# A change to a kernel

A Trainium2 kernel in Tile for eight cores. Each change is traced through the code before it is run; then its result is given, and at the end why.

## The inputs

From the reference program:

~~~python
kernel_name = 'mk_seq_postln_d1_jaxref_r8_e930ce'
~~~

The reference program's inputs, by name, type and shape, before any split over the cores:

~~~text
L0_attn_hidden_states: bfloat16 [32, 256, 128]
L0_attn_x_proj_mu: bfloat16 [128]
L0_attn_xl_w1: bfloat16 [32, 128]
L0_attn_xl_w2: bfloat16 [160, 32]
L0_attn_xl_b2: bfloat16 [160]
L0_attn_x_out_w: bfloat16 [128, 160]
L0_attn_x_bias: bfloat16 [5, 128]
L0_attn_r_w: bfloat16 [64, 128]
L0_attn_w_w1: bfloat16 [64, 128]
L0_attn_w_w2: bfloat16 [64, 64]
L0_attn_w_b: bfloat16 [64]
L0_attn_k_w: bfloat16 [64, 128]
L0_attn_v_w: bfloat16 [128, 128]
L0_attn_g_w: bfloat16 [128, 128]
L0_attn_bonus: bfloat16 [4, 16]
L0_attn_gn_weight: bfloat16 [128]
L0_attn_gn_bias: bfloat16 [128]
L0_attn_o_w: bfloat16 [128, 128]
L0_ffn_router_w: bfloat16 [128, 16]
L0_ffn_expert_bias: bfloat16 [16]
L0_ffn_shared_w1: bfloat16 [1, 128, 512]
L0_ffn_shared_b1: bfloat16 [1, 512]
L0_ffn_shared_w2: bfloat16 [1, 512, 128]
L0_ffn_shared_b2: bfloat16 [1, 128]
L0_ffn_routed_w1: bfloat16 [16, 128, 512]
L0_ffn_routed_b1: bfloat16 [16, 512]
L0_ffn_routed_w2: bfloat16 [16, 512, 128]
L0_ffn_routed_b2: bfloat16 [16, 128]
~~~

## The kernel

This version passes the check below. Parts that the changes do not touch are left out, as marked.

~~~python
import numpy as np
import concourse.bass as bass
from concourse import mybir
from concourse.libnrt import PhysicalAddress, get_dma_mask_from_physical, logical_to_physical_core_id
ACT = mybir.ActivationFunctionType
OP = mybir.AluOpType
F32 = mybir.dt.float32
BF = mybir.dt.bfloat16
I32 = mybir.dt.int32
AXL = mybir.AxisListType.X
NE = 16
D = 5
NS = NE + D
def input_shard_spec():
    return {"L0_attn_hidden_states": (("core_a", "core_b", "hbm"), None, None)}
def kernel(tc, ins, outs):
    nc = tc.nc
    A = {k.replace("L0_attn_", "a_").replace("L0_ffn_", "f_"): v for k, v in ins.items()}
    out = outs[0]
    V, S, T, P = nc.vector, nc.scalar, nc.tensor, nc.gpsimd
    from contextlib import ExitStack
    with ExitStack() as es:
        const = es.enter_context(tc.sbuf_pool(name="const", bufs=1))
        wk1 = es.enter_context(tc.sbuf_pool(name="wk1", bufs=1))
# ... lines 25 to 29 left out
        cur = [0]
        def bank(name):
            return psum.tile([128, 512], F32, name=name, tag=f"bank{cur[0]}")
        def bankb(name):
            return psum.tile([128, 1024], BF, name=name, tag=f"bank{cur[0]}")
# ... lines 35 to 54 left out
        tab["ones"] = np.ones((128, 128))
        tab["cst"] = np.broadcast_to(480.0 - 32.0 * np.arange(16)[None, :], (128, 16))
        tab["dg"] = np.broadcast_to(np.eye(16).reshape(1, -1), (128, 256))
        off, cols = {}, 0
        for k_, v_ in tab.items():
# ... lines 60 to 62 left out
        cdram = nc.inline_tensor(cdat, name="ctab")
        idram = nc.inline_tensor(np.broadcast_to(np.arange(512)[None, :], (128, 512)).astype(np.float16).copy(), name="itab")
        xt = const.tile([128, 8, 128], BF, name="xt")
        ct = const.tile([128, cols], BF, name="ct")
        cid = const.tile([128, 128], BF, name="cid")
        wn_a = const.tile([128, 128], BF, name="wn_a")
        wn_l = const.tile([32, 128], BF, name="wn_l")
        wn_w = const.tile([64, 128], BF, name="wn_w")
        wn_c = const.tile([128, 160], BF, name="wn_c")
        wn_d = const.tile([128, 32], BF, name="wn_d")
        wn_e = const.tile([32, 32], BF, name="wn_e")
        w2n = const.tile([64, 64], BF, name="w2n")
        wn_v = const.tile([128, 128], BF, name="wn_v")
        wn_g = const.tile([128, 128], BF, name="wn_g")
        wn_o = const.tile([128, 128], BF, name="wn_o")
        vr = const.tile([8, 128], BF, name="vr")
        vs = const.tile([8, 128], BF, name="vs")
        vb1 = const.tile([68, 128], BF, name="vb1")
        rw = const.tile([128, NE], BF, name="rw")
        b2r = const.tile([NE + 1, 128], BF, name="b2r")
        w1 = const.tile([128, NE + 1, 512], BF, name="w1")
        w2 = const.tile([128, NE + 1, 4, 128], BF, name="w2")
        every = const.tile([128, 8, 1024], BF, name="every")
        V.memset(vr[:], 0.0)
        V.memset(vs[:], 0.0)
        xv = A["a_hidden_states"].rearrange("b (h p) c -> p (b h) c", p=128)
        SP = nc.sync
        SP.dma_start(out=xt[:, 0:4, :], in_=xv[:, 0:4, :])
        S.dma_start(out=cid[:], in_=cdram[:, 0:128])
        SP.dma_start(out=wn_l[:], in_=A["a_xl_w1"][:, :])
        S.dma_start(out=vr[0:1, :], in_=A["a_x_proj_mu"][:].unsqueeze(0))
        P.dma_start(out=vr[1:6, :], in_=A["a_x_bias"][:, :])
        SP.dma_start(out=wn_d[:], in_=A["a_xl_w2"][0:128, :])
        S.dma_start(out=vr[6:7, :], in_=A["a_xl_b2"][0:128].unsqueeze(0))
        SP.dma_start(out=wn_e[:], in_=A["a_xl_w2"][128:160, :])
        S.dma_start(out=vr[7:8, 0:32], in_=A["a_xl_b2"][128:160].unsqueeze(0))
        SP.dma_start(out=xt[:, 4:8, :], in_=xv[:, 4:8, :])
        P.dma_start(out=vs[2:3, :], in_=A["a_gn_weight"][:].unsqueeze(0))
        P.dma_start(out=vs[3:4, :], in_=A["a_gn_bias"][:].unsqueeze(0))
        P.dma_start(out=vs[4:5, 0:NE], in_=A["f_expert_bias"][:].unsqueeze(0))
        SP.dma_start(out=wn_c[:], in_=A["a_x_out_w"][:, :])
        S.dma_start(out=vs[0:1, :].rearrange("p (b k) -> p b k", b=2), in_=A["a_w_b"][:].unsqueeze(0).unsqueeze(0).broadcast_to([1, 2, 64]))
        S.dma_start(out=vs[1:2, :].rearrange("p (b k) -> p b k", b=2), in_=A["a_bonus"].rearrange("h k -> (h k)").unsqueeze(0).unsqueeze(0).broadcast_to([1, 2, 64]))
        SP.dma_start(out=wn_w[:], in_=A["a_w_w1"][:, :])
        SP.dma_start(out=w2n[:], in_=A["a_w_w2"][:, :])
        SP.dma_start(out=wn_a[0:64, :], in_=A["a_r_w"][:, :])
        SP.dma_start(out=wn_a[64:128, :], in_=A["a_k_w"][:, :])
        SP.dma_start(out=wn_v[:], in_=A["a_v_w"][:, :])
        SP.dma_start(out=ct[:], in_=cdram[:, :])
        SP.dma_start(out=wn_g[:], in_=A["a_g_w"][:, :])
        SP.dma_start(out=wn_o[:], in_=A["a_o_w"][:, :])
        SP.dma_start(out=rw[:], in_=A["f_router_w"][:, :])
        SP.dma_start(out=b2r[0:NE, :], in_=A["f_routed_b2"][:, :])
        SP.dma_start(out=b2r[NE : NE + 1, :], in_=A["f_shared_b2"][:, :])
        SP.dma_start(out=vb1[0:64, :], in_=A["f_routed_b1"].rearrange("e (k p) -> (e k) p", p=128))
        SP.dma_start(out=vb1[64:68, :], in_=A["f_shared_b1"].rearrange("e (k p) -> (e k) p", p=128))
        SP.dma_start(out=w1[:, NE, :], in_=A["f_shared_w1"][0])
        SP.dma_start(out=w2[:, NE], in_=A["f_shared_w2"][0].rearrange("(k p) c -> p k c", p=128))
        for q in range(4):
            SP.dma_start(out=w1[:, 4 * q : 4 * q + 4, :], in_=A["f_routed_w1"][4 * q : 4 * q + 4].rearrange("e c f -> c e f"))
            SP.dma_start(
                out=w2[:, 4 * q : 4 * q + 4],
                in_=A["f_routed_w2"][4 * q : 4 * q + 4].rearrange("e (k p) c -> p e k c", p=128),
            )
        F16 = mybir.dt.float16
        iot = const.tile([128, 512], F16, name="iot")
        SP.dma_start(out=iot[:], in_=idram[:, :])
        ident = cid
        def ctv(k_):
            o_, n_ = off[k_]
            return ct[:, o_ : o_ + n_]
        hmb = ctv("hmb")
        mhalf = const.tile([128, 8], F32, name="mhalf")
        P.memset(mhalf[:], -0.5)
        zer = const.tile([128, 256], F32, name="zer")
        P.memset(zer[:], 0.0)
        warm = const.tile([128, 256], BF, name="warm")
        V.memset(warm[:], 0.0)
        wps = bank("ps_warm")
        with tc.high_priority(offset=-100000):
            for _ in range(26):
                T.matmul(wps[:, 0:256], lhsT=warm[:, 0:128], rhs=warm[:], start=True, stop=True, skip_group_check=True)
        def transposed(src, rows, cols_, name):
            ps = bankb("ps_" + name)
            T.transpose(out=ps[0:cols_, 0:rows], in_=src, identity=ident[0:rows, 0:rows])
            return ps
        xl1 = const.tile([128, 2, 32], BF, name="xl1")
        vec = const.tile([128, 8], F32, name="vec")
        ves = const.tile([128, 8], F32, name="ves")
        xl2 = const.tile([32, 160], BF, name="xl2")
        xo = const.tile([128, 128], BF, name="xo")
        xo4 = const.tile([32, 128], BF, name="xo4")
        wb = const.tile([128, 64], BF, name="wb")
        ww2 = const.tile([64, 64], BF, name="ww2")
        wrk = const.tile([128, 128], BF, name="wrk")
        hm = const.tile([128, 4], F32, name="hm")
        wv = const.tile([128, 128], BF, name="wv")
        wg = const.tile([128, 128], BF, name="wg")
        wo = const.tile([128, 128], BF, name="wo")
        gbc = const.tile([128, 256], BF, name="gbc")
        ebc = const.tile([128, NE], F32, name="ebc")
        iota16 = const.tile([128, NE], F32, name="iota16")
        vb = const.tile([128, 68], F32, name="vb")
        vb2 = const.tile([128, NE + 1, 8], F32, name="vb2")
        xna = const.tile([128, 8, 128], BF, name="xna")
        xTa = const.tile([128, 1024], BF, name="xTa")
        mifa = const.tile([128, 8, 2], F32, name="mifa")
        wtsa = const.tile([128, 8, 2], F32, name="wtsa")
        oh = const.tile([128, 8, 2, NE], BF, name="oh")
        mm = const.tile([128, 8, NE], BF, name="mm")
        cb = const.tile([128, 8, NE + 1], BF, name="cb")
        comb = const.tile([128, 8, NE + 1], F32, name="comb")
        cT = const.tile([NE + 1, 1024], BF, name="cT")
        b2s = const.tile([NE + 1, 128], BF, name="b2s")
        rk = const.tile([128, 8, 2], F32, name="rk")
        sls = const.tile([128, 8, 2], F32, name="sls")
        slo = const.tile([128, 8, 2], F32, name="slo")
        zb = const.tile([128, 256], BF, name="zb")
# ... lines 181 to 183 left out
        def prep_xl():
            ps = transposed(wn_l[:], 32, 128, "wl")
            S.copy(out=xl1[:, 0, :], in_=ps[:, 0:32])
            ps = transposed(vr[:], 8, 128, "vec")
            V.tensor_copy(vec[:], ps[:, 0:8])
            V.tensor_scalar(out=xl1[:, 1, :], in0=xl1[:, 0, :], scalar1=vec[:, 0:1], scalar2=None, op0=OP.mult)
        def prep_x0():
            ps = transposed(wn_d[:], 128, 32, "wd0")
            V.tensor_copy(xl2[:, 0:128], ps[0:32, 0:128])
            ps = transposed(wn_e[:], 32, 32, "wd1")
            V.tensor_copy(xl2[:, 128:160], ps[0:32, 0:32])
        def prep_mu():
            ps = transposed(wn_c[:, 0:128], 128, 128, "wc0")
            V.tensor_copy(xo[:], ps[:, 0:128])
            ps = transposed(wn_c[:, 128:160], 128, 32, "wc1")
            V.tensor_copy(xo4[:], ps[0:32, 0:128])
        def prep_w():
            ps = transposed(vs[:], 8, 128, "ves")
            S.copy(out=ves[:], in_=ps[:, 0:8])
            ps = transposed(wn_w[:], 64, 128, "wb")
            S.copy(out=wb[:], in_=ps[:, 0:64])
            ps = transposed(w2n[:], 64, 64, "w2n")
            S.copy(out=ww2[:], in_=ps[0:64, 0:64])
        def prep_rk():
            ps = transposed(wn_a[:], 128, 128, "wa")
            S.copy(out=wrk[:], in_=ps[:, 0:128])
            P.tensor_tensor(out=hm[:], in0=hmb[:, 0:4], in1=hmb[:, 4:8], op=OP.add)
        def prep_v():
            psf = bank("ps_v")
            T.matmul(psf[:, 0:128], lhsT=wn_v[:], rhs=ctv("cen"), start=True, stop=True)
            S.copy(out=wv[:], in_=psf[:, 0:128])
            ps = transposed(wn_g[:], 128, 128, "wg")
            S.copy(out=wg[:], in_=ps[:, 0:128])
        def prep_bc():
            psf = bank("ps_bc")
            selv = ctv("sel").rearrange("p (u c) -> p u c", u=3)
            for u in range(3):
                T.matmul(psf[:, 128 * u : 128 * u + 128], lhsT=selv[0:8, u, :], rhs=vs[:], start=True, stop=True)
            S.activation(out=gbc[:], in_=psf[:, 0:256], func=ACT.Copy, scale=0.5)
            S.copy(out=ebc[:], in_=psf[:, 256 : 256 + NE])
            P.tensor_copy(iota16[:], ctv("iota"))
        def prep_o():
            ps = transposed(wn_o[:], 128, 128, "wo")
            S.copy(out=wo[:], in_=ps[:, 0:128])
            ps = transposed(vb1[:], 68, 128, "vb1")
            S.copy(out=vb[:], in_=ps[:, 0:68])
        LV = (128, 64, 32, 16, 8, 4, 2, 1)
        hT = const.tile([128, 4, 257], BF, name="hT")
        V.memset(hT[:, :, 0:1], 0.0)
        osb = const.tile([128, 8, 128], BF, name="osb")
        Kz = [const.tile([128, 2, 2, 64], BF, name=f"Kz{g}") for g in range(2)]
        Rz = [const.tile([128, 4, 2, 2, 64], BF, name=f"Rz{g}") for g in range(2)]
# ... lines 236 to 239 left out
        Lp = [const.tile([128, 257], F32, name=f"Lp{g}") for g in range(2)]
        def attention(g):
# ... lines 242 to 247 left out
            hc = work.tile([128, 512], BF, name="hc")
            P.tensor_copy(hc[:].rearrange("p (b t) -> p b t", b=2), h)
            yield
            dl = work.tile([128, 2, 256], BF, name="dl")
# ... lines 252 to 258 left out
            t1 = work.tile([32, 512], BF, name="t1", tag="t1")
# ... lines 260 to 266 left out
            x1 = work.tile([128, 512], BF, name="x1", tag="x1")
# ... lines 268 to 272 left out
            x14 = work.tile([32, 512], BF, name="x14", tag="x14")
# ... lines 274 to 278 left out
            for n in range(5):
# ... lines 280 to 285 left out
                d = work.tile([128, 2, 256], BF, name=f"dm{n}")
                df = d[:].rearrange("p b t -> p (b t)")
                if n >= 3:
                    mu_ = work.tile([128, 512], BF, name=f"mu{n}")
# ... lines 290 to 302 left out
            tw = work.tile([64, 2, 256], BF, name="tw", tag="tw")
# ... lines 304 to 309 left out
            ew = work.tile([128, 256], F32, name="ew")
            yield
            S.activation(out=ew[:], in_=ps[:, 0:256], func=ACT.Exp, bias=ves[:, 0:1])
            lw = work.tile([128, 256], F32, name="lw")
# ... lines 314 to 316 left out
            L = Lp[g]
# ... lines 318 to 331 left out
            kb = work.tile([128, 256], BF, name="kb")
            S.copy(out=kb[:], in_=psk[:, 0:256])
            rb = work.tile([128, 256], BF, name="rb")
            S.copy(out=rb[:], in_=psr[:, 0:256])
            yield
            r4 = work.tile([128, 4, 256], BF, name="r4")
            for hh in range(4):
                V.tensor_scalar(out=r4[:, hh, :], in0=rb[:], scalar1=hm[:, hh : hh + 1], scalar2=None, op0=OP.mult)
            rkb = work.tile([128, 256], BF, name="rkb")
# ... lines 341 to 350 left out
            vv = work.tile([128, 4, 4, 32], BF, name="vv")
# ... lines 352 to 359 left out
            tg = work.tile([128, 512], BF, name="tg")
            S.activation(out=tg[:], in_=ps[:], func=ACT.Tanh, scale=0.5)
            yield
            sg = work.tile([128, 4, 128], BF, name="sg")
# ... lines 364 to 366 left out
            sgw = work.tile([128, 4, 128], BF, name="sgw")
            P.tensor_tensor(out=sgw[:], in0=sg[:], in1=gbc[:, 0:128].unsqueeze(1).broadcast_to([128, 4, 128]), op=OP.mult)
            sgb = work.tile([128, 4, 128], BF, name="sgb")
# ... lines 370 to 375 left out
            cc = work.tile([128, 2, 8], F32, name="cc")
            V.tensor_copy(cc[:].rearrange("p a b -> p (a b)"), psc[:, 0:16])
            vc = work.tile([128, 4, 4, 32], BF, name="vc")
# ... lines 379 to 387 left out
            for grp_i, grp in enumerate(((128, 64, 32), (16, 8, 4, 2))):
                D = work.tile([128, len(grp), 2, 128], F32, name=f"D{grp_i}", tag=f"tD{grp_i}")
# ... lines 390 to 398 left out
                E = work.tile([128, len(grp), 2, 128], BF, name=f"E{grp_i}", tag=f"tE{grp_i}")
                S.activation(out=E[:].rearrange("p u k c -> p (u k c)"), in_=D[:].rearrange("p u k c -> p (u k c)"), func=ACT.Exp)
                yield
                for u, m in enumerate(grp):
# ... lines 403 to 407 left out
                    else:
                        Kc[m] = work.tile([128, 128], BF, name=f"Kc{m}")
                        Rc[m] = work.tile([128, 4, 128], BF, name=f"Rc{m}")
# ... lines 411 to 417 left out
            Aoff = work.tile([128, 2, 4, 128], BF, name="Aoff", tag="tE1")
            Adg = work.tile([128, 4, 4, 128], BF, name="Adg", tag="tD1")
            kodd = kb[:].rearrange("p (n h) -> p n h", h=2)
            rodd = r4[:].rearrange("p a (n h) -> p a n h", h=2)
            for b2 in range(2):
                R = slice(64 * b2, 64 * b2 + 64)
# ... lines 424 to 431 left out
                M2 = work.tile([128, 4, 128], BF, name=f"M2{b2}")
# ... lines 433 to 451 left out
                for d in range(2):
                    pv = psA[d][:].rearrange("p (a b) -> p a b", a=4)
                    for q in range(2):
                        Q = slice(64 * d + 32 * q, 64 * d + 32 * q + 32)
# ... lines 456 to 474 left out
            sq = work.tile([128, 16, 32], F32, name="sq", tag="tD0")
            S.activation(out=sq[:].rearrange("p a b -> p (a b)"), in_=pso[:], func=ACT.Square, scale=float(1.0 / np.sqrt(32.0)))
            yield
            var = work.tile([128, 16], F32, name="var")
            V.tensor_reduce(out=var[:], in_=sq[:], axis=AXL, op=OP.add)
            V.tensor_scalar(out=var[:], in0=var[:], scalar1=1e-5, scalar2=None, op0=OP.add)
            y = work.tile([128, 16], F32, name=f"nry{g}")
            yi = work.tile([128, 16], I32, name="nryi")
            V.tensor_scalar(out=yi[:], in0=var[:].bitcast(I32), scalar1=1, scalar2=None, op0=OP.logical_shift_right)
            V.tensor_scalar(out=y[:].bitcast(I32), in0=yi[:], scalar1=-1.0, scalar2=float(0x5F3759DF), op0=OP.mult, op1=OP.add)
            for it in range(2):
                yield
                ta = work.tile([128, 16], F32, name=f"nra{it}")
                V.scalar_tensor_tensor(out=ta[:], in0=y[:], scalar=-0.5, in1=y[:], op0=OP.mult, op1=OP.mult)
                yield
                tb2 = work.tile([128, 16], F32, name=f"nrb{it}")
                V.tensor_mul(tb2[:], ta[:], var[:])
                y2 = work.tile([128, 16], F32, name=f"nry_{it}")
# ... lines 493 to 495 left out
            on = work.tile([128, 16, 32], BF, name="on", tag="t1")
            V.tensor_tensor(out=on[:], in0=pso[:].rearrange("p (a b) -> p a b", b=32), in1=y[:].unsqueeze(2).broadcast_to([128, 16, 32]), op=OP.mult)
            yield
            on2 = work.tile([128, 512], BF, name="on2", tag="x1")
            V.tensor_mul(on2[:], on[:].rearrange("p a b -> p (a b)"), sgw[:].rearrange("p a b -> p (a b)"))
            yield
            on3 = work.tile([128, 4, 128], BF, name="on3", tag="x14")
# ... lines 503 to 508 left out
            oT = work.tile([128, 512], BF, name="oT", tag="tw")
# ... lines 510 to 524 left out
        def rsqrt(src, n, eps, pool):
            t = [pool.tile([128, n], F32, name=f"nr{n}_{q}") for q in range(9)]
            ti = pool.tile([128, n], I32, name=f"nri{n}")
            V.tensor_scalar(out=t[0][:], in0=src, scalar1=eps, scalar2=None, op0=OP.add)
            V.tensor_scalar(out=ti[:], in0=t[0][:].bitcast(I32), scalar1=1, scalar2=None, op0=OP.logical_shift_right)
            V.tensor_scalar(out=t[1][:].bitcast(I32), in0=ti[:], scalar1=-1.0, scalar2=float(0x5F3759DF), op0=OP.mult, op1=OP.add)
            y = t[1]
            for it in range(2):
                a_, b_, c_ = t[2 + 3 * it : 5 + 3 * it]
                V.scalar_tensor_tensor(out=a_[:], in0=y[:], scalar=-0.5, in1=y[:], op0=OP.mult, op1=OP.mult)
                V.tensor_mul(b_[:], a_[:], t[0][:])
                V.scalar_tensor_tensor(out=c_[:], in0=b_[:], scalar=1.5, in1=y[:], op0=OP.add, op1=OP.mult)
                y = c_
            return y
        def layernorm(src, dst, pool):
            n = len(src)
            st = pool.tile([128, n, 6], F32, name="ln_st")
            mv = pool.tile([128, n, 2], F32, name="ln_mv")
# ... lines 543 to 546 left out
            rs = pool.tile([128, n], F32, name="ln_rs")
            t = pool.tile([128, n], F32, name="ln_t")
            P.tensor_scalar(out=t[:], in0=mv[:, :, 1], scalar1=1e-5, scalar2=None, op0=OP.add)
            P.tensor_tensor(out=rs[:], in0=t[:], in1=mhalf[:, 0:n], op=OP.pow)
            for i in range(n):
                V.tensor_scalar(out=dst[i], in0=src[i], scalar1=mv[:, i, 0:1], scalar2=rs[:, i : i + 1], op0=OP.subtract, op1=OP.mult)
        def prep_moe():
            V.tensor_copy(vb2[:, :, 0:4], vb[:].rearrange("p (e k) -> p e k", k=4))
            V.tensor_scalar(out=vb2[:, :, 4:8], in0=vb[:].rearrange("p (e k) -> p e k", k=4), scalar1=-1.0, scalar2=None, op0=OP.mult)
            z = work.tile([128, NE, 2, NE], BF, name="zb1")
            dg = ctv("dg").rearrange("p (a b) -> p a b", a=NE)
            for k in range(2):
                V.tensor_tensor(out=z[:, :, k, :], in0=dg, in1=vb2[:, 0:NE, 2 + k : 3 + k].broadcast_to([128, NE, NE]), op=OP.mult)
            ps = bank("ps_b2")
            for e in range(NE):
                for k in range(2):
                    T.matmul(ps[0:NE, 0:128], lhsT=z[:, e, k, :], rhs=w2[:, e, 2 + k, :], start=(e == 0 and k == 0), stop=(e == NE - 1 and k == 1))
            V.tensor_copy(b2s[:], b2r[:])
            V.tensor_tensor(out=b2s[0:NE, :], in0=ps[0:NE, 0:128], in1=b2r[0:NE, :], op=OP.add)
        def route(g):
            work = wkA[g]
            G = slice(4 * g, 4 * g + 4)
            ps = bank("ps_lg")
            for i in range(4):
                T.matmul(ps[:, NE * i : NE * i + NE], lhsT=xTa[:, 512 * g + 128 * i : 512 * g + 128 * i + 128], rhs=rw[:], start=True, stop=True)
            lg = work.tile([128, 4, NE], F32, name="lg")
            V.tensor_tensor(out=lg[:], in0=ps[:, 0 : 4 * NE].rearrange("p (a b) -> p a b", a=4), in1=ebc[:].unsqueeze(1).broadcast_to([128, 4, NE]), op=OP.add)
            mx = work.tile([128, 4, 8], F32, name="mx")
            mi = work.tile([128, 4, 8], mybir.dt.uint32, name="mi")
            for i in range(4):
                V.max(out=mx[:, i, :], in_=lg[:, i, :])
            for i in range(4):
                V.max_index(out=mi[:, i, :], in_max=mx[:, i, :], in_values=lg[:, i, :])
            mif = mifa[:, G, :]
            V.tensor_copy(mif, mi[:, :, 0:2])
            V.tensor_tensor(out=oh[:, G], in0=iota16[:].unsqueeze(1).unsqueeze(1).broadcast_to([128, 4, 2, NE]), in1=mif.unsqueeze(3).broadcast_to([128, 4, 2, NE]), op=OP.is_equal)
            V.tensor_tensor(out=mm[:, G, :], in0=oh[:, G, 0, :], in1=oh[:, G, 1, :], op=OP.add)
            psr_ = bank("ps_rk")
            T.matmul(psr_[:, 0 : 4 * NE], lhsT=ctv("ut"), rhs=mm[:, G, :].rearrange("p j e -> p (j e)"), start=True, stop=True)
            sq_ = work.tile([128, 4, 2, NE], F32, name="sq_")
            V.tensor_tensor(out=sq_[:], in0=oh[:, G], in1=psr_[:, 0 : 4 * NE].rearrange("p (j e) -> p j e", e=NE).unsqueeze(2).broadcast_to([128, 4, 2, NE]), op=OP.mult)
            V.tensor_reduce(out=rk[:, G, :], in_=sq_[:], axis=AXL, op=OP.add)
            s0 = work.tile([128, 4, 2], F32, name="s0")
            V.scalar_tensor_tensor(out=s0[:], in0=mif, scalar=32.0, in1=rk[:, G, :], op0=OP.mult, op1=OP.add)
            s1 = work.tile([128, 4, 2], F32, name="s1")
            V.tensor_scalar(out=s1[:], in0=rk[:, G, :], scalar1=31.5, scalar2=4096.0, op0=OP.is_gt, op1=OP.mult)
            V.tensor_add(sls[:, G, :], s0[:], s1[:])
            dif = work.tile([128, 4], F32, name="dif")
            P.tensor_tensor(out=dif[:], in0=mx[:, :, 1], in1=mx[:, :, 0], op=OP.subtract)
            ex = work.tile([128, 4], F32, name="ex")
            S.activation(out=ex[:], in_=dif[:], func=ACT.Exp)
            den = work.tile([128, 4], F32, name="den")
            V.tensor_scalar(out=den[:], in0=ex[:], scalar1=1.0, scalar2=None, op0=OP.add)
            V.reciprocal(out=wtsa[:, G, 0], in_=den[:])
            V.tensor_mul(wtsa[:, G, 1], ex[:], wtsa[:, G, 0])
            cm = work.tile([128, 4, 2, NE], F32, name="cm")
            P.tensor_tensor(out=cm[:], in0=oh[:, G], in1=wtsa[:, G, :].unsqueeze(3).broadcast_to([128, 4, 2, NE]), op=OP.mult)
            P.tensor_tensor(out=comb[:, G, 0:NE], in0=cm[:, :, 0, :], in1=cm[:, :, 1, :], op=OP.add)
            P.tensor_copy(cb[:, G, 0:NE], comb[:, G, 0:NE])
            pst = bankb("ps_cT")
            for i in range(4):
                T.transpose(out=pst[0 : NE + 1, 128 * i : 128 * i + 128], in_=cb[:, 4 * g + i, :], identity=ident[:])
            S.copy(out=cT[:, 512 * g : 512 * g + 512], in_=pst[0 : NE + 1, 0:512])
        for g in range(2):
            cur[0] = g
            for _ in attention(g):
                pass
            route(g)
        def n32(ap):
            return ap.rearrange("p (n s) -> p n s", s=32)
        def place(j, slots, c0, r0, nr, pm, E_=V):
            w_ = 32 * nr
            ta_ = work.tile([128, w_], BF, name=f"pwa{w_}")
            tb_ = work.tile([128, w_], BF, name=f"pwb{w_}")
            E_.tensor_scalar(out=ta_[:], in0=iot[:, c0 : c0 + w_], scalar1=slots[:, j, 0:1], scalar2=wtsa[:, j, 0:1], op0=OP.is_equal, op1=OP.mult)
            E_.tensor_scalar(out=tb_[:], in0=iot[:, c0 : c0 + w_], scalar1=slots[:, j, 1:2], scalar2=wtsa[:, j, 1:2], op0=OP.is_equal, op1=OP.mult)
            E_.tensor_tensor(out=Pw[:, r0 : r0 + nr, j, :], in0=n32(ta_[:]), in1=n32(tb_[:]), op=OP.add)
            pv = Pw[:, r0 : r0 + nr, j, :]
            if E_ is V:
                S.activation(out=n32(pm), in_=pv, func=ACT.Sign)
            else:
                E_.tensor_scalar(out=n32(pm), in0=pv, scalar1=0.0, scalar2=None, op0=OP.is_gt)
        def evac(k, out, in_):
            if k:
                V.tensor_copy(out, in_)
            else:
                S.copy(out=out, in_=in_)
        def dispatch(g, pm, r0, nr, eng):
            w_ = 32 * nr
            ps = bank("ps_xg")
            for jj in range(4):
                T.matmul(ps[:, w_ * jj : w_ * jj + w_], lhsT=xna[:, 4 * g + jj, :], rhs=pm[:, jj, :], start=True, stop=True, skip_group_check=True)
            evac(eng, xg[:, r0 : r0 + nr, 4 * g : 4 * g + 4, :], ps[:, 0 : 4 * w_].rearrange("p (j r s) -> p r j s", j=4, r=nr))
        def back(g, r0, nr, eng):
            ps = bankb("ps_pt")
            for r in range(nr):
                T.transpose(out=ps[:, 128 * r : 128 * r + 128], in_=Pw[:, r0 + r, 4 * g : 4 * g + 4, :].rearrange("p j s -> p (j s)"), identity=ident[:])
            evac(eng, pt[:, r0 : r0 + nr, g, :], ps[:, 0 : 128 * nr].rearrange("p (r t) -> p r t", t=128))
        def shared_h(g):
            for k in range(4):
                ps = bank("ps_hs")
                T.matmul(ps[:], lhsT=w1[:, NE, 128 * k : 128 * k + 128], rhs=xTa[:, 512 * g : 512 * g + 512], start=True, stop=True)
                S.activation(out=hs[:, g, k, :], in_=ps[:], func=ACT.Relu, bias=vb2[:, NE, k : k + 1])
        def prep(g):
            for part in range(2):
                pm = work.tile([128, 4, 256], BF, name="pm")
                for jj in range(4):
                    place(4 * g + jj, sls, 256 * part, 8 * part, 8, pm[:, jj, :])
                for q in range(2):
                    dispatch(g, pm[:, :, 128 * q : 128 * q + 128], 8 * part + 4 * q, 4, q if g else 0)
                back(g, 8 * part, 8, 0)
        es0.close()
        big = es.enter_context(tc.sbuf_pool(name="big", bufs=1))
        work = es.enter_context(tc.sbuf_pool(name="workp", bufs=2))
        xg = big.tile([128, NS, 8, 32], BF, name="xg")
        pt = big.tile([128, NS, 2, 128], BF, name="pt")
        Pw = big.tile([128, NS, 8, 32], BF, name="Pw")
        hs = big.tile([128, 2, 4, 512], BF, name="hs")
        cur[0] = 0
        prep_moe()
        prep(0)
        shared_h(0)
        AX = [bank(f"AX{q}") for q in range(4)]
        def accv(j):
            return AX[j % 4][:, 128 * (j // 4) : 128 * (j // 4) + 128]
        def acc_init(g):
            for i in range(4):
                j = 4 * g + i
                T.matmul(accv(j), lhsT=ident[:], rhs=xna[:, j, :], start=False, stop=False, skip_group_check=True)
                T.matmul(accv(j), lhsT=cT[:, 128 * j : 128 * j + 128], rhs=b2s[:], start=False, stop=False, skip_group_check=True)
                for k in range(4):
                    T.matmul(accv(j), lhsT=hs[:, g, k, 128 * i : 128 * i + 128], rhs=w2[:, NE, k, :], start=False, stop=False, skip_group_check=True)
        for q in range(4):
            T.matmul(AX[q][:, 0:256], lhsT=ident[:], rhs=zb[:], start=True, stop=False, skip_group_check=True)
        acc_init(0)
        cur[0] = 1
        prep(1)
        ps = bank("ps_ct")
        T.matmul(ps[:, 0:128], lhsT=ctv("ones"), rhs=mm[:].rearrange("p j e -> p (j e)"), start=True, stop=True)
        nmx = wk1.tile([128, NE], F32, name="nmx")
        V.tensor_reduce(out=nmx[:], in_=ps[:, 0:128].rearrange("p (j e) -> p e j", e=NE), axis=AXL, op=OP.max)
        x1_ = wk1.tile([128, NE], F32, name="x1_")
        x2_ = wk1.tile([128, NE], F32, name="x2_")
        x3_ = wk1.tile([128, NE], F32, name="x3_")
        V.tensor_scalar(out=x1_[:], in0=nmx[:], scalar1=32.5, scalar2=None, op0=OP.is_gt)
        V.scalar_tensor_tensor(out=x2_[:], in0=nmx[:], scalar=64.5, in1=x1_[:], op0=OP.is_gt, op1=OP.add)
        V.scalar_tensor_tensor(out=x3_[:], in0=nmx[:], scalar=96.5, in1=x2_[:], op0=OP.is_gt, op1=OP.add)
        inc = wk1.tile([128, NE], F32, name="inc")
        V.tensor_tensor_scan(out=inc[:], data0=x3_[:], data1=zer[:, 0:NE], initial=0.0, op0=OP.add, op1=OP.add)
        ec = wk1.tile([1, D, NE], F32, name="ec")
        P.tensor_tensor(out=ec[:], in0=inc[0:1, :].unsqueeze(1).broadcast_to([1, D, NE]), in1=iota16[0:1, 0:D].unsqueeze(2).broadcast_to([1, D, NE]), op=OP.subtract)
        e2_ = wk1.tile([1, D, NE], F32, name="e2_")
        V.tensor_scalar(out=e2_[:], in0=ec[:], scalar1=0.5, scalar2=None, op0=OP.is_lt)
        eid = wk1.tile([1, D + 1], F32, name="eid")
        V.tensor_reduce(out=eid[:, 0:D], in_=e2_[:], axis=AXL, op=OP.add)
        V.tensor_copy(eid[:, D : D + 1], inc[0:1, NE - 1 : NE])
        eii = wk1.tile([1, D + 1], I32, name="eii")
        V.tensor_scalar(out=eii[:, 0:D], in0=eid[:, 0:D], scalar1=15.0, scalar2=None, op0=OP.min)
        V.tensor_copy(eii[:, D : D + 1], eid[:, D : D + 1])
        w1o = [wk1.tile([128, 512], BF, name=f"w1o{d}") for d in range(D)]
        w2o = [wk1.tile([128, 4, 128], BF, name=f"w2o{d}") for d in range(D)]
        vbo = [wk1.tile([128, 8], F32, name=f"vbo{d}") for d in range(D)]
        for d in range(D):
            ev = nc.sync.value_load(eii[0:1, d : d + 1], min_val=0, max_val=15)
            SP.dma_start(out=w1o[d][:], in_=A["f_routed_w1"][bass.ds(ev, 1)].rearrange("e c f -> c (e f)"))
            SP.dma_start(out=w2o[d][:], in_=A["f_routed_w2"][bass.ds(ev, 1)].rearrange("e (k p) c -> p (e k) c", p=128))
            SP.dma_start(out=vbo[d][:], in_=vb2[:, bass.ds(ev, 1), :].rearrange("p e k -> p (e k)"))
        shared_h(1)
        acc_init(1)
        def overflow():
            ob = wk1.tile([128, NE], F32, name="ob")
            V.tensor_sub(ob[:], inc[:], x3_[:])
            obb = wk1.tile([128, NE], F32, name="obb")
            V.tensor_scalar(out=obb[:], in0=ob[:], scalar1=32.0, scalar2=-32.0, op0=OP.mult, op1=OP.add)
            sq_ = wk1.tile([128, 8, 2, NE], F32, name="osq")
            P.tensor_tensor(out=sq_[:], in0=oh[:], in1=obb[:].unsqueeze(1).unsqueeze(1).broadcast_to([128, 8, 2, NE]), op=OP.mult)
            red = wk1.tile([128, 8, 2], F32, name="red")
            V.tensor_reduce(out=red[:], in_=sq_[:], axis=AXL, op=OP.add)
            o1 = wk1.tile([128, 8, 2], F32, name="o1")
            V.tensor_scalar(out=o1[:], in0=rk[:], scalar1=31.5, scalar2=4096.0, op0=OP.is_lt, op1=OP.mult)
            o2 = wk1.tile([128, 8, 2], F32, name="o2")
            V.tensor_add(o2[:], red[:], rk[:])
            V.tensor_add(slo[:], o1[:], o2[:])
            pmo = wk1.tile([128, 8, 32 * D], BF, name="pmo")
            for j in range(8):
                place(j, slo, 0, NE, D, pmo[:, j, :])
            for g in range(2):
                for q in range(0, D, 4):
                    n = min(4, D - q)
                    dispatch(g, pmo[:, 4 * g : 4 * g + 4, 32 * q : 32 * q + 32 * n], NE + q, n, g)
                back(g, NE, D, g)
        yb = [const.tile([128, 2, 128], BF, name=f"yb{r}") for r in range(3)]
        hhs = [big.tile([128, 4, 256], BF, name=f"hh{r}") for r in range(3)]
        def weights(rho):
            if rho < NE:
                return w1[:, rho, :], w2[:, rho], vb2[:, rho, :]
            return w1o[rho - NE][:], w2o[rho - NE][:], vbo[rho - NE][:]
        def r_h(rho):
            w1v, _, bv = weights(rho)
            hh = hhs[rho % 3]
            xr = xg[:, rho].rearrange("p j s -> p (j s)")
            for kk in range(2):
                ps = bank("ps_h")
                for k in range(2):
                    kq = 2 * kk + k
                    T.matmul(ps[:, 256 * k : 256 * k + 256], lhsT=w1v[:, 128 * kq : 128 * kq + 128], rhs=xr, start=True, stop=True, skip_group_check=True)
                if kk == 0:
                    for k in range(2):
                        S.activation(out=hh[:, k, :], in_=ps[:, 256 * k : 256 * k + 256], func=ACT.Relu, bias=bv[:, k : k + 1])
                else:
                    V.tensor_tensor(out=hh[:, 2:4, :], in0=ps[:].rearrange("p (k n) -> p k n", k=2), in1=bv[:, 6:8].unsqueeze(2).broadcast_to([128, 2, 256]), op=OP.max)
        def r_y(rho):
            _, w2v, _ = weights(rho)
            hh = hhs[rho % 3]
            psy = bank("ps_y")
            for hf in range(2):
                for k in range(4):
                    T.matmul(psy[:, 128 * hf : 128 * hf + 128], lhsT=hh[:, k, 128 * hf : 128 * hf + 128], rhs=w2v[:, k, :], start=(k == 0), stop=(k == 3), skip_group_check=True)
            S.copy(out=yb[rho % 3][:].rearrange("p a b -> p (a b)"), in_=psy[:, 0:256])
        def r_c(rho):
            for hf in range(2):
                for jj in range(4):
                    R = slice(32 * jj, 32 * jj + 32)
                    T.matmul(accv(4 * hf + jj), lhsT=pt[R, rho, hf, :], rhs=yb[rho % 3][R, hf, :], start=False, stop=(rho == NS - 1), skip_group_check=True)
        r_h(0)
        for rho in range(NS):
            if rho == 4:
                overflow()
            if rho + 1 < NS:
                r_h(rho + 1)
            r_y(rho)
            if rho:
                r_c(rho - 1)
        r_c(NS - 1)
        tot = nc.values_load(eii[0:1, D : D + 1], min_val=0, max_val=64)
        flat = Pw[:].rearrange("p n j s -> p (n j s)")
        facc = [flat[:, 1024 * i : 1024 * i + 1024].bitcast(F32) for i in range(3)]
        with tc.If(tot > D):
            for g in range(2):
                acc = facc[0]
                ps = bank("ps_f")
                for i in range(4):
                    sj = slice(512 * g + 128 * i, 512 * g + 128 * i + 128)
                    T.matmul(ps[:, 128 * i : 128 * i + 128], lhsT=cT[:, sj], rhs=b2r[:], start=True, stop=False)
                    T.matmul(ps[:, 128 * i : 128 * i + 128], lhsT=xTa[:, sj], rhs=ident[:], start=False, stop=True)
                V.tensor_copy(acc, ps[:])
                for e in range(NE + 1):
                    hv = hs[:, e % 2]
                    for k in range(4):
                        ps = bank("ps_f")
                        T.matmul(ps[:], lhsT=w1[:, e, 128 * k : 128 * k + 128], rhs=xTa[:, 512 * g : 512 * g + 512], start=True, stop=True)
                        S.activation(out=hv[:, k, :], in_=ps[:], func=ACT.Relu, bias=vb2[:, e, k : k + 1])
                    ps = bank("ps_f")
                    for i in range(4):
                        for k in range(4):
                            T.matmul(ps[:, 128 * i : 128 * i + 128], lhsT=hv[:, k, 128 * i : 128 * i + 128], rhs=w2[:, e, k, :], start=(k == 0), stop=(k == 3))
                    acc2 = facc[1 + e % 2]
                    for i in range(4):
                        sl_ = slice(128 * i, 128 * i + 128)
                        V.scalar_tensor_tensor(out=acc2[:, sl_], in0=ps[:, sl_], scalar=comb[:, 4 * g + i, e : e + 1], in1=acc[:, sl_], op0=OP.mult, op1=OP.add)
                    acc = acc2
                for i in range(4):
                    V.tensor_copy(accv(4 * g + i), acc[:, 128 * i : 128 * i + 128])
        st = wk1.tile([128, 8, 6], F32, name="fst")
        mv = wk1.tile([128, 8, 2], F32, name="fmv")
        for g in range(2):
            for j in range(4 * g, 4 * g + 4):
                V.bn_stats(out=st[:, j, :], in_=accv(j))
            for j in range(4 * g, 4 * g + 4):
                V.bn_aggr(out=mv[:, j, :], in_=st[:, j, :])
        rs = rsqrt(mv[:, :, 1], 8, 1e-5, wk1)
        nb = wk1.tile([128, 8], F32, name="fnb")
        V.scalar_tensor_tensor(out=nb[:], in0=mv[:, :, 0], scalar=-1.0, in1=rs[:], op0=OP.mult, op1=OP.mult)
# ... lines 820 to 848 left out
~~~

## The check

Each version is built for the chip and then run in the instruction-level simulator with its race detector on. The run must end, and the outputs must be finite and agree with the reference within bounds. A version can fail by a data race, a semaphore race, a deadlock, NaN or inf, wrong values, a read of memory that it has not written, or a refusal by the build. The simulator fills memory that was never written with NaN and refuses most reads of bytes that still belong to an earlier tile. Tile gives a tile its slot at its first write; tiles of one tag take their slots in the order in which the code first writes them, while other ready work may be reordered; a deadlock over slots is found when the kernel is built.

## Change 1, to the kernel above

~~~diff
--- before.py
+++ after.py
@@ -80,6 +80,8 @@
         vb1 = const.tile([68, 128], BF, name="vb1")
         rw = const.tile([128, NE], BF, name="rw")
         b2r = const.tile([NE + 1, 128], BF, name="b2r")
+        b1a = const.tile([128, 512], BF, name="b1a")
+        V.memset(b1a[:], 0.0)
         w1 = const.tile([128, NE + 1, 512], BF, name="w1")
         w2 = const.tile([128, NE + 1, 4, 128], BF, name="w2")
         every = const.tile([128, 8, 1024], BF, name="every")
@@ -114,6 +116,7 @@
         SP.dma_start(out=rw[:], in_=A["f_router_w"][:, :])
         SP.dma_start(out=b2r[0:NE, :], in_=A["f_routed_b2"][:, :])
         SP.dma_start(out=b2r[NE : NE + 1, :], in_=A["f_shared_b2"][:, :])
+        SP.dma_start(out=b1a[0:NE, :], in_=A["f_routed_b1"][:, :])
         SP.dma_start(out=vb1[0:64, :], in_=A["f_routed_b1"].rearrange("e (k p) -> (e k) p", p=128))
         SP.dma_start(out=vb1[64:68, :], in_=A["f_shared_b1"].rearrange("e (k p) -> (e k) p", p=128))
         SP.dma_start(out=w1[:, NE, :], in_=A["f_shared_w1"][0])
@@ -163,7 +166,7 @@
         ebc = const.tile([128, NE], F32, name="ebc")
         iota16 = const.tile([128, NE], F32, name="iota16")
         vb = const.tile([128, 68], F32, name="vb")
-        vb2 = const.tile([128, NE + 1, 8], F32, name="vb2")
+        vb2 = const.tile([128, NE + 1, 4], F32, name="vb2")
         xna = const.tile([128, 8, 128], BF, name="xna")
         xTa = const.tile([128, 1024], BF, name="xTa")
         mifa = const.tile([128, 8, 2], F32, name="mifa")
@@ -173,7 +176,6 @@
         cb = const.tile([128, 8, NE + 1], BF, name="cb")
         comb = const.tile([128, 8, NE + 1], F32, name="comb")
         cT = const.tile([NE + 1, 1024], BF, name="cT")
-        b2s = const.tile([NE + 1, 128], BF, name="b2s")
         rk = const.tile([128, 8, 2], F32, name="rk")
         sls = const.tile([128, 8, 2], F32, name="sls")
         slo = const.tile([128, 8, 2], F32, name="slo")
@@ -552,17 +554,6 @@
                 V.tensor_scalar(out=dst[i], in0=src[i], scalar1=mv[:, i, 0:1], scalar2=rs[:, i : i + 1], op0=OP.subtract, op1=OP.mult)
         def prep_moe():
             V.tensor_copy(vb2[:, :, 0:4], vb[:].rearrange("p (e k) -> p e k", k=4))
-            V.tensor_scalar(out=vb2[:, :, 4:8], in0=vb[:].rearrange("p (e k) -> p e k", k=4), scalar1=-1.0, scalar2=None, op0=OP.mult)
-            z = work.tile([128, NE, 2, NE], BF, name="zb1")
-            dg = ctv("dg").rearrange("p (a b) -> p a b", a=NE)
-            for k in range(2):
-                V.tensor_tensor(out=z[:, :, k, :], in0=dg, in1=vb2[:, 0:NE, 2 + k : 3 + k].broadcast_to([128, NE, NE]), op=OP.mult)
-            ps = bank("ps_b2")
-            for e in range(NE):
-                for k in range(2):
-                    T.matmul(ps[0:NE, 0:128], lhsT=z[:, e, k, :], rhs=w2[:, e, 2 + k, :], start=(e == 0 and k == 0), stop=(e == NE - 1 and k == 1))
-            V.tensor_copy(b2s[:], b2r[:])
-            V.tensor_tensor(out=b2s[0:NE, :], in0=ps[0:NE, 0:128], in1=b2r[0:NE, :], op=OP.add)
         def route(g):
             work = wkA[g]
             G = slice(4 * g, 4 * g + 4)
@@ -646,7 +637,7 @@
             for k in range(4):
                 ps = bank("ps_hs")
                 T.matmul(ps[:], lhsT=w1[:, NE, 128 * k : 128 * k + 128], rhs=xTa[:, 512 * g : 512 * g + 512], start=True, stop=True)
-                S.activation(out=hs[:, g, k, :], in_=ps[:], func=ACT.Relu, bias=vb2[:, NE, k : k + 1])
+                S.activation(out=hs[:, k, :], in_=ps[:], func=ACT.Relu, bias=vb2[:, NE, k : k + 1])
         def prep(g):
             for part in range(2):
                 pm = work.tile([128, 4, 256], BF, name="pm")
@@ -661,10 +652,52 @@
         xg = big.tile([128, NS, 8, 32], BF, name="xg")
         pt = big.tile([128, NS, 2, 128], BF, name="pt")
         Pw = big.tile([128, NS, 8, 32], BF, name="Pw")
-        hs = big.tile([128, 2, 4, 512], BF, name="hs")
+        hs = big.tile([128, 4, 512], BF, name="hs")
+        yall = [big.tile([128, NE, 128], BF, name=f"yall{g}") for g in range(2)]
+        hq = [big.tile([128, 4, 128], BF, name=f"hq{q}") for q in range(3)]
+        def rounds(g):
+            for r0 in range(0, NE, 4):
+                psy = None
+                for rho in range(r0, r0 + 4):
+                    ps = bank("ps_h")
+                    xr = xg[:, rho, 4 * g : 4 * g + 4, :].rearrange("p j s -> p (j s)")
+                    hh = hq[rho % 3]
+                    hf_ = hh[:].rearrange("p k n -> p (k n)")
+                    for k in range(4):
+                        kc = slice(128 * k, 128 * k + 128)
+                        T.matmul(ps[:, kc], lhsT=w1[:, rho, kc], rhs=xr, start=True, stop=(g == 1), skip_group_check=True)
+                        if g == 0:
+                            T.matmul(ps[:, kc], lhsT=b1a[:, kc], rhs=ident[:, rho : rho + 1].broadcast_to([128, 128]), start=False, stop=True, skip_group_check=True)
+                    if g == 0:
+                        if rho % 4 == 3:
+                            V.tensor_scalar(out=hf_, in0=ps[:], scalar1=0.0, scalar2=None, op0=OP.max)
+                        else:
+                            S.activation(out=hf_, in_=ps[:], func=ACT.Relu)
+                    else:
+                        for k in range(4):
+                            kc = slice(128 * k, 128 * k + 128)
+                            if rho % 2 == 0:
+                                V.tensor_scalar(out=hh[:, k, :], in0=ps[:, kc], scalar1=vb2[:, rho, k : k + 1], scalar2=0.0, op0=OP.add, op1=OP.max)
+                            else:
+                                S.activation(out=hh[:, k, :], in_=ps[:, kc], func=ACT.Relu, bias=vb2[:, rho, k : k + 1])
+                    if psy is None:
+                        psy = bank("ps_y")
+                    c0 = 128 * (rho - r0)
+                    for k in range(4):
+                        T.matmul(psy[:, c0 : c0 + 128], lhsT=hh[:, k, :], rhs=w2[:, rho, k, :], start=(k == 0), stop=(k == 3), skip_group_check=True)
+                evac(r0 // 4 % 2, yall[g][:, r0 : r0 + 4, :].rearrange("p r c -> p (r c)"), psy[:])
+        def combine(g, rr):
+            for rho in rr:
+                for jj in range(4):
+                    R = slice(32 * jj, 32 * jj + 32)
+                    T.matmul(accv(4 * g + jj), lhsT=pt[R, rho, g, :], rhs=yall[g][R, rho, :], start=False, stop=False, skip_group_check=True)
         cur[0] = 0
         prep_moe()
         prep(0)
+        cur[0] = 1
+        prep(1)
+        cur[0] = 0
+        rounds(0)
         shared_h(0)
         AX = [bank(f"AX{q}") for q in range(4)]
         def accv(j):
@@ -673,14 +706,14 @@
             for i in range(4):
                 j = 4 * g + i
                 T.matmul(accv(j), lhsT=ident[:], rhs=xna[:, j, :], start=False, stop=False, skip_group_check=True)
-                T.matmul(accv(j), lhsT=cT[:, 128 * j : 128 * j + 128], rhs=b2s[:], start=False, stop=False, skip_group_check=True)
+                T.matmul(accv(j), lhsT=cT[:, 128 * j : 128 * j + 128], rhs=b2r[:], start=False, stop=False, skip_group_check=True)
                 for k in range(4):
-                    T.matmul(accv(j), lhsT=hs[:, g, k, 128 * i : 128 * i + 128], rhs=w2[:, NE, k, :], start=False, stop=False, skip_group_check=True)
+                    T.matmul(accv(j), lhsT=hs[:, k, 128 * i : 128 * i + 128], rhs=w2[:, NE, k, :], start=False, stop=False, skip_group_check=True)
         for q in range(4):
             T.matmul(AX[q][:, 0:256], lhsT=ident[:], rhs=zb[:], start=True, stop=False, skip_group_check=True)
         acc_init(0)
+        combine(0, range(NE))
         cur[0] = 1
-        prep(1)
         ps = bank("ps_ct")
         T.matmul(ps[:, 0:128], lhsT=ctv("ones"), rhs=mm[:].rearrange("p j e -> p (j e)"), start=True, stop=True)
         nmx = wk1.tile([128, NE], F32, name="nmx")
@@ -705,7 +738,7 @@
         V.tensor_copy(eii[:, D : D + 1], eid[:, D : D + 1])
         w1o = [wk1.tile([128, 512], BF, name=f"w1o{d}") for d in range(D)]
         w2o = [wk1.tile([128, 4, 128], BF, name=f"w2o{d}") for d in range(D)]
-        vbo = [wk1.tile([128, 8], F32, name=f"vbo{d}") for d in range(D)]
+        vbo = [wk1.tile([128, 4], F32, name=f"vbo{d}") for d in range(D)]
         for d in range(D):
             ev = nc.sync.value_load(eii[0:1, d : d + 1], min_val=0, max_val=15)
             SP.dma_start(out=w1o[d][:], in_=A["f_routed_w1"][bass.ds(ev, 1)].rearrange("e c f -> c (e f)"))
@@ -736,14 +769,12 @@
                     dispatch(g, pmo[:, 4 * g : 4 * g + 4, 32 * q : 32 * q + 32 * n], NE + q, n, g)
                 back(g, NE, D, g)
         yb = [const.tile([128, 2, 128], BF, name=f"yb{r}") for r in range(3)]
-        hhs = [big.tile([128, 4, 256], BF, name=f"hh{r}") for r in range(3)]
+        hhs = [big.tile([128, 4, 256], BF, name=f"hh{r}") for r in range(2)]
         def weights(rho):
-            if rho < NE:
-                return w1[:, rho, :], w2[:, rho], vb2[:, rho, :]
             return w1o[rho - NE][:], w2o[rho - NE][:], vbo[rho - NE][:]
         def r_h(rho):
             w1v, _, bv = weights(rho)
-            hh = hhs[rho % 3]
+            hh = hhs[rho % 2]
             xr = xg[:, rho].rearrange("p j s -> p (j s)")
             for kk in range(2):
                 ps = bank("ps_h")
@@ -754,10 +785,11 @@
                     for k in range(2):
                         S.activation(out=hh[:, k, :], in_=ps[:, 256 * k : 256 * k + 256], func=ACT.Relu, bias=bv[:, k : k + 1])
                 else:
-                    V.tensor_tensor(out=hh[:, 2:4, :], in0=ps[:].rearrange("p (k n) -> p k n", k=2), in1=bv[:, 6:8].unsqueeze(2).broadcast_to([128, 2, 256]), op=OP.max)
+                    for k in range(2):
+                        V.tensor_scalar(out=hh[:, 2 + k, :], in0=ps[:, 256 * k : 256 * k + 256], scalar1=bv[:, 2 + k : 3 + k], scalar2=0.0, op0=OP.add, op1=OP.max)
         def r_y(rho):
             _, w2v, _ = weights(rho)
-            hh = hhs[rho % 3]
+            hh = hhs[rho % 2]
             psy = bank("ps_y")
             for hf in range(2):
                 for k in range(4):
@@ -768,14 +800,15 @@
                 for jj in range(4):
                     R = slice(32 * jj, 32 * jj + 32)
                     T.matmul(accv(4 * hf + jj), lhsT=pt[R, rho, hf, :], rhs=yb[rho % 3][R, hf, :], start=False, stop=(rho == NS - 1), skip_group_check=True)
-        r_h(0)
-        for rho in range(NS):
-            if rho == 4:
-                overflow()
+        rounds(1)
+        combine(1, range(NE))
+        overflow()
+        r_h(NE)
+        for rho in range(NE, NS):
             if rho + 1 < NS:
                 r_h(rho + 1)
             r_y(rho)
-            if rho:
+            if rho > NE:
                 r_c(rho - 1)
         r_c(NS - 1)
         tot = nc.values_load(eii[0:1, D : D + 1], min_val=0, max_val=64)
@@ -791,7 +824,7 @@
                     T.matmul(ps[:, 128 * i : 128 * i + 128], lhsT=xTa[:, sj], rhs=ident[:], start=False, stop=True)
                 V.tensor_copy(acc, ps[:])
                 for e in range(NE + 1):
-                    hv = hs[:, e % 2]
+                    hv = hs
                     for k in range(4):
                         ps = bank("ps_f")
                         T.matmul(ps[:], lhsT=w1[:, e, 128 * k : 128 * k + 128], rhs=xTa[:, 512 * g : 512 * g + 512], start=True, stop=True)
~~~

### Trace

1. The diff, hunk by hunk.
   - New tile `b1a` [128, 512] BF in `const`, zeroed by `V.memset`.
   - A new SP DMA fills `b1a[0:NE, :]` from `f_routed_b1`.
   - `vb2` shrinks to 4 entries per expert; `b2s` goes.
   - `prep_moe` loses the negated bias, `z`, the `ps_b2` bank and both `b2s` writes.
   - `hs` loses its g dimension: [128, 4, 512]. `shared_h`, `acc_init` and the fallback index it accordingly.
   - New `yall0/1` [128, 16, 128], `hq0..2` [128, 4, 128], and functions `rounds` and `combine`.
   - `prep(1)` moves ahead of `rounds(0)`, under `cur[0] = 1`; `combine(0, ...)` follows `acc_init(0)`.
   - `acc_init` uses `b2r` in place of `b2s`.
   - `vbo` becomes 4 wide; `hhs` has two tiles; `r_h`, `r_y`, `r_c` serve rho 16..20 only, after `overflow()`.

2. Is the arithmetic still the same function? The old code used `max(x, -b)` for k = 2, 3 and repaired the missing b through `b2s`. The new `r_h` computes `add` of `bv[:, 2 + k : 3 + k]`, then `max` with 0.0, which is relu(x + b). The repair term must therefore vanish, and `rhs=b2r[:]` does drop it. The fallback already used `b2r` with the plain relu. Both sides moved together.

3. Does the matmul bias in `rounds(0)` give the right value? `lhsT=b1a[:, kc]` against `ident[:, rho : rho + 1].broadcast_to([128, 128])` gives out[m, n] = b1a[rho, 128k + m]. `vb1` splits the same DRAM row as `(k p)`, so vb[p, 4e + k] = b1[e, 128k + p], the same number. Rows 16..127 contribute 0 × 0: the memset covers all 128 partitions and the DMA writes only rows 0..15. The memset precedes the DMA in the code, and Tile orders that overlap. The source is [16, 512], since 64 rows of 128 come from it. It loads into BF on SP as `vb1` does, so no cast is added.

4. PSUM flags in `rounds(0)`, rho = 0: k = 0 issues `start=True` on columns 0:128, clearing the bank's bits and setting these; the bias matmul with `start=False` then adds. At k = 1 the start clears the bank's bits again, but columns 0:128 are complete, and the Trainium skill's PSUM page says only bits are cleared, never data. The last trip, k = 3, is alike. For g = 1 each k is a single start/stop. In `psy`, c0 runs 0, 128, 256, 384, and each expert's four-k group ends before the next starts. No open sum is lost.

5. Can slots deadlock? `AX` needs four live tiles of tag `bank0`, so that tag has at least four slots. In `rounds`, first writes run ps(0), psy, ps(1), ps(2), ps(3). With four slots, ps(3) takes ps(0)'s slot, which is released once the relu for rho 0 has read it; that relu needs nothing later. The next quartet's psy waits at most on finished ps readers, and the old psy goes at `evac`. `shared_h(0)` and then AX0..3 need all earlier `bank0` tiles released; none of their readers depends on AX. `prep(1)` uses `bank1` and waits on nothing from `bank0` tiles still held. `rounds(1)` repeats this on `bank1`, with no cycle.

6. `hq[rho % 3]`: rho 0 and rho 3 share hq0. The write at rho 3 must follow the four matmuls reading it at rho 0, a tracked write-after-read on one allocated tile. Those matmuls write psy, already placed. `yall[g]` is written four experts at a time: r0 = 0, 4, 8, 12 cover 0..15, matching `range(NE)` in `combine`.

7. Does single `hs` lose data? `shared_h(1)` overwrites what `acc_init(0)` reads as `hs[:, k, 128 * i ...]`. `acc_init(0)` is earlier in the code, so Tile makes the ScalarE writes wait for those matmuls. `acc_init(1)` follows `shared_h(1)`. In the fallback `hv = hs` accepts `hv[:, k, :]`, with the same ordering across e. The cost is overlap only.

8. `combine` geometry: psy partitions are hh's columns, that is 32·jj + s, because `xr` flattens (j s). `pt[R, rho, g, :]` is the transpose of `Pw` over (j s), giving the same partitions and 128 tokens. Target `accv(4 * g + jj)` is AX[jj], so row tile jj always lands in its own bank. The skill's tiling warning concerns different row tiles writing one bank at once. A full-height matmul of `acc_init(1)` may follow `combine(0)` in AX[jj], a pairing that also occurred in the reverse order. It occupies the row strip that tile jj uses, and the TensorE page says MATMULs start and complete in program order. No same-time write from a disjoint row strip arises.

9. Readers before writers under moved code: `rounds(1)` reads `xg[:, rho, 4:8, :]` from `prep(1)`, earlier. `combine(1)` reads `pt[..., 1, :]` from `back(1, ...)`, earlier. `accv` is defined before `combine(0)` is called. `r_h(NE)` reads `xg[:, 16]`, written by `overflow()` just above; `vbo` DMAs read `vb2[..., :]` as [128, 4] into [128, 4]. With `hhs[rho % 2]`, r_h(17) writes tile 1 while r_y(16) reads tile 0; r_h(18) follows r_y(16) and is ordered. `if rho > NE` runs r_c 16..19, and the final call does 20.

10. Operand legality: the `tensor_scalar` forms that add a bias have one PSUM input, an fp32 [128, 1] SBUF scalar and an immediate, with BF output in SBUF. Relu without a bias has the form of the existing Tanh call. The step-0 moving operand is a free-dimension step with partitions in dim 0, which fits the SBUF page. Each matmul writes 128 columns. `hf_` is 512 wide, as is `ps`.

11. Space: added 1024 + 8192 + 3072 = 12288 bytes per partition. Removed are 272 (`vb2`), 256 (`b2s`), 4096 (`hs`), 2048 (`hhs`), 80 (`vbo`) and two `zb1` buffers of 1024. The net is about +3488. The whole total cannot be formed, since pool lines are left out, but the printed later-phase tiles come to well below the roughly 208 KiB usable.

12. Weighing: no certain fault was found. The riskiest new access is the accumulated bias matmul with the broadcast `ident` column; the full `V.memset(b1a[:], 0.0)` and the `start=False` directly after its own start close it. Remaining doubt lies in unseen pool sizes and builder treatment of the broadcast operand. The forecast is that this version passes.

Verdict before the run: it passes the check (chance of passing: 86 in 100).

### Result

The version failed with a data race.

~~~text
concourse.bass_interp.WorkerRaceCondition: Worker process crashed during simulation: 1 (exit code 1), 2 (exit code 1), 3 (exit code 1), 4 (exit code 1), 5 (exit code 1), 6 (exit code 1), 7 (exit code 1), 8 (exit code 1)
Worker 1 raised bass_rust.PsumBankConflict: PSUM bank conflict (core 0): PE WRITE(AX1_1596) and the earlier PE WRITE(AX1_1596) both use PSUM bank 0, partitions 0-31, and nothing orders them: the earlier instruction is PE instruction #1384 and engine PE is only synchronized with PE instructions through #1364. PSUM collision: two Tensor Engine matmuls from different row tiles (stationary operands at SBUF partitions 0 and 32, tiling mode 32x128) write the same PSUM bank quadrant (partitions 0-127 and 0-127) without ordering. The PE array runs different row tiles of one tiling mode concurrently; o [cut]
Prior Instruction I-1610 :  PE Matmult out=[dt.float32@AX1_1596_set:[[512, 128], [1, 128]]] in=[dt.bfloat16@b2r_126_set:[[128, 17], [1, 128]], dt.bfloat16@cT_235_set+128:[[1024, 17], [1, 128]]] start_tensor_calc=False stop_tensor_calc=False tile_size=(32, 128) tile_position=(0, 0) ldweights=False  layer=timed_kernel
Current Instruction I-1628 :  PE Matmult out=[dt.float32@AX1_1596_set:[[512, 128], [1, 128]]] in=[dt.bfloat16@yall0_1157_set+65536:[[2048, 32], [1, 128]], dt.bfloat16@pt_1154_set+172032:[[5376, 32], [1, 128]]] start_tensor_calc=False stop_tensor_calc=False tile_size=(32, 128) tile_position=(32, 0) ldweights=False  layer=timed_kernel
Prior Instruction Traceback:
File "kernel.py", line 714, in kernel
acc_init(0)
File "kernel.py", line 709, in acc_init
T.matmul(accv(j), lhsT=cT[:, 128 * j : 128 * j + 128], rhs=b2r[:], start=False, stop=False, skip_group_check=True)
~~~

## Trying a fix

Step 9 of the trace leaves one pair open. The message names I-1610, the `cT`/`b2r` matmul of `acc_init(0)`, and I-1628, the first jj = 1 matmul of `combine(0, range(NE))`. Both write AX1. `cT` has NE + 1 = 17 rows, so I-1610 runs as row tile 0 in mode 32x128; I-1628 runs as row tile 32. Formerly `r_c(0)` waited for a `yb` copy whose `r_y` matmuls came later than `acc_init(0)`. Now `yall0` is filled before `acc_init(0)`, and nothing makes PE wait past #1364, short of #1384. Moving the combine behind `acc_init(0)` set this off; jj = 2 and 3 are alike, and so is `acc_init(1)` after `combine(0)`. The repair must remove row tile 0 from AX1..3. Zero-padding both operands to 128 rows makes every `acc_init` matmul full height and needs no particular order. The explanation in the message is cut.

~~~diff
--- before.py
+++ after.py
@@ -80,5 +80,6 @@
         vb1 = const.tile([68, 128], BF, name="vb1")
         rw = const.tile([128, NE], BF, name="rw")
-        b2r = const.tile([NE + 1, 128], BF, name="b2r")
+        b2r = const.tile([128, 128], BF, name="b2r")
+        V.memset(b2r[:], 0.0)
         b1a = const.tile([128, 512], BF, name="b1a")
         V.memset(b1a[:], 0.0)
@@ -176,5 +177,6 @@
         cb = const.tile([128, 8, NE + 1], BF, name="cb")
         comb = const.tile([128, 8, NE + 1], F32, name="comb")
-        cT = const.tile([NE + 1, 1024], BF, name="cT")
+        cT = const.tile([128, 1024], BF, name="cT")
+        V.memset(cT[:], 0.0)
         rk = const.tile([128, 8, 2], F32, name="rk")
         sls = const.tile([128, 8, 2], F32, name="sls")
@@ -598,5 +600,5 @@
             for i in range(4):
                 T.transpose(out=pst[0 : NE + 1, 128 * i : 128 * i + 128], in_=cb[:, 4 * g + i, :], identity=ident[:])
-            S.copy(out=cT[:, 512 * g : 512 * g + 512], in_=pst[0 : NE + 1, 0:512])
+            S.copy(out=cT[0 : NE + 1, 512 * g : 512 * g + 512], in_=pst[0 : NE + 1, 0:512])
         for g in range(2):
             cur[0] = g
~~~

Every AX[jj] writer is then full height or row tile jj. By the message, row tiles collide within one tiling mode; full-height matmuls are of another mode than the 32-row combine matmuls, so that pairing is accepted. Rows 17..127 add 0 × 0, in the fallback too. Space is unchanged, since a short tile already reserves all partitions. The remaining risk is a left-out use of either tile, or a later fault that this one hid. Chance of passing: 85 in 100.

The patched version passed the check.

The pass confirms padding as a cure; no order is added, and the patched version was not run on a chip. It gives up short operands.

Corrections: the pair belongs to step 8, not "Step 9". "must remove" is too strong: a completion wait would serve. "Every AX[jj] writer" omits the fallback's `V.tensor_copy`. "so is `acc_init(1)`" was never reached; in printed order, waits on `shared_h(1)`'s `hs` stand between.

## Why change 1 failed

The rule is in the message and on the Trainium skill's PSUM page: different row tiles of one tiling mode may not write the same quadrant of one bank unordered, and queue order alone does not count. In the passing kernel the wait for `yb[0]` stood between the two writers.

Chip harm is unclear. Full-height matmuls stand between, and the skill says matmuls complete in program order, yet it also demands synchronization.

The trace in hindsight. Step 8 went wrong. It called the matmuls of `acc_init` "full-height", looked at `acc_init(1)` after `combine(0)`, and ended "No same-time write from a disjoint row strip arises". The nearer pair, `acc_init(0)` then `combine(0, range(NE))`, was not examined, and the height of each operand was not read, though `cT = const.tile([NE + 1, 1024]` shows it.

The step also leaned on matmuls completing in program order, although the PSUM page leaves different row tiles to software. Listing the waits lost when `r_h` and `r_y` left the gap between `acc_init(0)` and the combining matmuls would have shown it. Step 12 ranked the `b1a` matmul riskiest; the patched version keeps it and passes. The sums in step 11 recount correctly: 12288 - 8800 = 3488.

To carry over. When a change moves row-tiled matmuls next to other writers of the same PSUM bank, read the start partition and the partition count of every stationary operand there. Where two matmuls run as different row tiles of one tiling mode and write the same quadrants of the bank, find a completion wait or an explicit drain between them, or remove the pair, as the padding does here.
